# A change to a kernel

A Trainium2 kernel in Tile. Each change is traced through the code before it is run; then its result is given, and at the end why.

## The inputs

From the reference program:

~~~python
kernel_name = 'mk_macaron_d1_jaxref_r4_9d5a06'
~~~

The reference program's inputs, by name, type and shape:

~~~text
L0_attn_x: float32 [4, 1024, 256]
L0_attn_lnq_s: float32 [256]
L0_attn_lnq_b: float32 [256]
L0_attn_Wq: float32 [256, 1024]
L0_attn_bq: float32 [1024]
L0_attn_lnk_s: float32 [256]
L0_attn_lnk_b: float32 [256]
L0_attn_Wk: float32 [256, 1024]
L0_attn_bk: float32 [1024]
L0_attn_lnv_s: float32 [256]
L0_attn_lnv_b: float32 [256]
L0_attn_Wv: float32 [256, 1024]
L0_attn_bv: float32 [1024]
L0_attn_Wo: float32 [1024, 256]
L0_attn_bo: float32 [256]
L0_attn_lnm_s: float32 [256]
L0_attn_lnm_b: float32 [256]
L0_attn_W1: float32 [256, 512]
L0_attn_b1: float32 [512]
L0_attn_W2: float32 [512, 256]
L0_attn_b2: float32 [256]
L0_ffn_gate_W: float32 [256, 8]
L0_ffn_W1: float32 [8, 256, 128]
L0_ffn_b1: float32 [8, 128]
L0_ffn_W2: float32 [8, 128, 256]
L0_ffn_b2: float32 [8, 256]
L0_ffn_Ws1: float32 [256, 128]
L0_ffn_bs1: float32 [128]
L0_ffn_Ws2: float32 [128, 256]
L0_ffn_bs2: float32 [256]
L0_ffn_route_scale: float32 []
~~~

## The kernel

This version passes the check below.

~~~python
import math
import concourse.bass as bass
import concourse.tile as tile
from concourse import mybir, bass_isa
from concourse.masks import make_identity
F32 = mybir.dt.float32
F16 = mybir.dt.float16
I32 = mybir.dt.int32
AF = mybir.ActivationFunctionType
ALU = mybir.AluOpType
AX = mybir.AxisListType
PSUM = bass.MemoryType.PSUM
P = 128
D = 256
S = 1024
NT = S // P
H = 16
HD = 64
NPAIR = H // 2
E = 8
HID = 128
MH = 512
EPS = 1e-5
CX = 4.0
CXA = 0.125
CQK = 2.0
AQK = CXA * CQK
CV = 256.0
AV = CXA * CV
CWO = 32.0
CW1 = 32.0
CG = 16.0
CW2 = 32.0
NOSYNC = mybir.DependencyInfo(mybir.DependencyClass.NoSync, mybir.DependencyReason.DATA)
ORDER = (8, 0, 1, 2, 3, 4, 5, 6, 7)
BC = 0
KEEP = 1
SPL = 1
OD = 4
TQ = 0
BXF = 1
BWQ = 1
QG = 'sync'
QO = 'sync'
JL = 0.3
BX = 2
AHEAD = 1
KW = 8
FILL = 0.75
JOBS = (0.35, 0.35, 0.35, 0.1)
BLD = 2
BU = 2
BGB = 4
BH = 1
BAT = 2
PR = (0, 200, 50)
XP = 1
AP_ = 1
SY = 3
OY = 0
MY = 0
GELU_C = 0.044715
PN = 1
RB = 1
BWO = 1
HACT = (1,)
BPT = 3
BPK = 4
LT = 1
LV = 3
NV = 3
LM = 6
CM = 256.0
class Job:
    def __init__(self, prep, burst, second, after=None, dep=None):
        self.prep, self.burst, self.second = prep, burst, second
        self.after, self.dep, self.done = after, dep, False
class Kernel:
    def __init__(self, tc, a, nb):
        self.tc, self.nc, self.a, self.nb = tc, tc.nc, a, nb
        self.n = 0
        self.fill, self.owed = [], 0.0
        self.jobs, self.job_owed, self.runner, self.idle = [], 0.0, self.run_jobs(), True
        self.behind = None
        self.before, self.since, self.in_gelu = {}, {}, False
        self.held, self.kept = {}, []
        self.paced = []
    def tile(self, pool, shape, dt, tag, **kw):
        self.n += 1
        return pool.tile(shape, dt, tag=tag, name=f"{tag}_{self.n}", **kw)
    def S_(self):
        return self.tile(self.psS, [P, 1024], F32, "S")[:]
    def F_(self):
        return self.tile(self.psF, [P, 512], F32, "F")
    def run(self):
        tc = self.tc
        with tc.tile_pool(name="const", bufs=1) as self.cp, \
             tc.tile_pool(name="main", bufs=1) as self.mp, \
             tc.tile_pool(name="dram", bufs=1, space=bass.MemoryType.DRAM) as self.dp, \
             tc.tile_pool(name="psS", bufs=2, space=PSUM) as self.psS, \
             tc.tile_pool(name="psA", bufs=1, space=PSUM) as self.psA, \
             tc.tile_pool(name="psF", bufs=3, space=PSUM) as self.psF:
            self.x1d = [self.tile(self.dp, [S, D], F32, f"x1d{b}") for b in range(self.nb)]
            self.gd = self.tile(self.dp, [2 * self.nb, E, S], F32, "gd")
            self.av = self.tile(self.psA, [P, 512], F32, "av")
            self.xa, self.h, self.ln1, self.unbiased = {}, {}, {}, []
            with tc.tile_pool(name="setup", bufs=3) as self.sp:
                x0 = {i: self.load_x(0, i) for i in range(2)}
                ffn, rest = self.setup_ffn(), self.setup_attention()
                next(ffn)
                self.fronts = [self.front(b, x0 if b == 0 else None) for b in range(min(self.nb, 3))]
                self.jobs += self.fronts[0]
                for _ in self.jobs[0].prep:
                    pass
                self.finish(ffn)
                if AHEAD and self.nb > 1:
                    self.jobs += self.fronts[1]
                self.finish_jobs(self.fronts[0])
                self.finish(rest)
                self.add_bo()
            with tc.tile_pool(name="att", bufs=1) as self.ap:
                self.attention()
                self.drain()
                self.finish_jobs(self.jobs[:])
                self.finish_jobs(self.last)
    def push(self, rank, g):
        at = len(self.fill)
        while at and self.fill[at - 1][0] > rank:
            at -= 1
        self.fill.insert(at, (rank, g))
        return g
    def pump(self, budget, job_budget):
        self.owed += budget
        while self.owed > 0 and self.fill:
            self.step()
        self.owed = min(self.owed, 1.0)
        self.job_owed += job_budget
        while self.job_owed > 0 and not (self.idle and not self.jobs):
            self.job_step()
        self.job_owed = min(self.job_owed, 1.0)
    def step(self):
        item = self.fill[0]
        c = next(item[1], None)
        if c is None:
            self.fill.remove(item)
        else:
            self.owed -= c
    def job_step(self):
        self.job_owed -= next(self.runner)
    def run_jobs(self):
        last = None
        def prep_next():
            if self.jobs and (self.jobs[0].dep is None or self.jobs[0].dep.done):
                next(self.jobs[0].prep, None)
        def end():
            nonlocal last
            if last is not None:
                for c in last.after() if last.after else ():
                    yield c
                last.done = True
                last = None
        while True:
            if not self.jobs or (self.jobs[0].dep and not self.jobs[0].dep.done):
                yield from end()
            while not self.jobs:
                self.idle = True
                yield 0
            self.idle = False
            job = self.jobs.pop(0)
            for _ in job.prep:
                pass
            hp = self.tile(self.mp, [P, 2, E + 1, 512], F16, "hp", bufs=BH)
            for c in job.burst(hp):
                yield c
            yield from end()
            for t in range(4):
                for c in job.second(t, hp):
                    for _ in range(max(1, round(c * PN))):
                        prep_next()
                    yield c
            last = job
    def late(self, i, name):
        if name is not None:
            self.tc.add_manual_dep(i.ins, name, NOSYNC, reason="order")
    def tabled(self, out, in_, func, **kw):
        i = self.nc.scalar.activation(out, in_, func, **kw).ins
        gelu = func == AF.Gelu
        if gelu != self.in_gelu:
            self.before, self.since, self.in_gelu = self.since, {}, gelu
        for name in [self.since["last"]] if func != AF.Tanh and "last" in self.since else self.before.values():
            self.tc.add_manual_dep(i, name, NOSYNC, reason="table order")
        self.since[i.name if func == AF.Tanh else "last"] = i.name
    def drain(self, g=None):
        while self.fill and (g is None or any(x[1] is g for x in self.fill)):
            self.step()
    def finish_jobs(self, jobs):
        while not all(j.done for j in jobs):
            self.job_step()
    def finish(self, g):
        for _ in g:
            pass
    def split_w(self, src, scale, col, name, width):
        nc = self.nc
        C = src.shape[1]
        if name is None:
            hi = self.tile(self.sp, [P, C, width], F16, "sph", bufs=2)
            lo = self.tile(self.sp, [P, C, width], F16, "spl", bufs=2)
        else:
            hi = self.cp.tile([P, C, width], F16, tag=name + "h", name=name + "h")
            lo = self.cp.tile([P, C, width], F16, tag=name + "l", name=name + "l")
        eng = nc.gpsimd if C > 1 and width > E and SPL else nc.vector
        def go():
            for c in range(C):
                x = src[:, c, :]
                if col is None and eng is nc.vector:
                    nc.scalar.mul(hi[:, c, :], x, scale)
                    eng.scalar_tensor_tensor(lo[:, c, :], x, scale, hi[:, c, :], ALU.mult, ALU.subtract)
                else:
                    i = (eng.tensor_scalar(x, x, scale, None, ALU.mult) if col is None else
                         eng.tensor_scalar(x, x, col[:, c:c + 1], scale, ALU.mult, ALU.mult))
                    if eng is nc.vector:
                        self.late(i, self.held.get("router"))
                    nc.scalar.copy(hi[:, c, :], x)
                    eng.tensor_tensor(lo[:, c, :], x, hi[:, c, :], ALU.subtract)
                yield 0
        return hi, lo, go()
    def split_to(self, src, scale, col, dram, at):
        C, width = src.shape[1:]
        hi, lo, g = self.split_w(src, scale, col, None, width)
        yield from g
        for i, t in enumerate((hi, lo)):
            self.nc.sync.dma_start(dram[i, :, at:at + C * width].rearrange("p (c n) -> p c n", c=C), t[:])
    def split_now(self, *args):
        hi, lo, g = self.split_w(*args)
        for _ in g:
            pass
        return hi, lo
    def cols(self, ap, n, name):
        t = self.cp.tile([P, n], F32, tag=name, name=name)
        self.nc.sync.dma_start(t[:], ap.rearrange("(c p) -> p c", p=P), allow_slow_non_contiguous=True)
        return t
    def load_w(self, ap, c, width):
        t = self.tile(self.sp, [P, c, width], F32, "wload")
        self.nc.sync.dma_start(t[:], ap.rearrange("(c p) n -> p c n", p=P))
        return t
    def bias_cols(self, w, bcol, scale, base, name):
        nc = self.nc
        n = base.shape[1]
        out = self.cp.tile([P, n], F32, tag=name, name=name)
        ps = self.av[:, :P]
        for i in range(n):
            for kc in range(2):
                m = nc.tensor.matmul(ps[:, i:i + 1], w[:, kc, i * P:(i + 1) * P], bcol[:, kc:kc + 1],
                                     start=(kc == 0), stop=(kc == 1))
                if kc == 0:
                    self.late(m, self.held["gates"])
        nc.vector.tensor_tensor(out[:], ps[:, :n], base[:], ALU.add)
        nc.vector.tensor_scalar(out[:], out[:], scale, None, ALU.mult)
        return out
    def row_bcast(self, ap, n, name):
        t = self.cp.tile([P, n], F32, tag=name, name=name)
        self.nc.sync.dma_start(t[:], ap.rearrange("(o n) -> o n", o=1).broadcast_to([P, n]))
        return t
    def setup_ffn(self):
        nc, a, cp = self.nc, self.a, self.cp
        self.ident = cp.tile([P, P], F32, tag="ident", name="ident")
        make_identity(nc, self.ident[:])
        gw = self.tile(self.sp, [P, 2, E], F32, "gwl", bufs=1)
        nc.sync.dma_start(gw[:], a["gW"].rearrange("(c p) n -> p c n", p=P))
        self.rs = self.row_bcast(a["rs"], 1, "rs")
        self.mhalf = cp.tile([P, 4, 2], F32, tag="mhalf", name="mhalf")
        nc.gpsimd.memset(self.mhalf[:], -0.5)
        wf = self.tile(self.sp, [P, E + 1, 512], F32, "wf", bufs=1)
        for kc in range(2):
            nc.sync.dma_start(wf[:, :E, kc * HID:(kc + 1) * HID],
                              a["W1f"][:, kc * P:(kc + 1) * P, :].rearrange("e p h -> p e h"))
            nc.sync.dma_start(wf[:, E, kc * HID:(kc + 1) * HID], a["Ws1"][kc * P:(kc + 1) * P, :])
        self.b1 = cp.tile([P, E + 1], F32, tag="b1f", name="b1f")
        nc.sync.dma_start(self.b1[:, :E], a["b1f"].rearrange("e p -> p e"), allow_slow_non_contiguous=True)
        nc.sync.dma_start(self.b1[:, E:], a["bs1"].rearrange("(p o) -> p o", o=1), allow_slow_non_contiguous=True)
        nc.sync.dma_start(wf[:, :E, 2 * HID:], a["W2f"].rearrange("e p n -> p e n"))
        nc.sync.dma_start(wf[:, E, 2 * HID:], a["Ws2"])
        b2 = self.tile(self.sp, [E + 1, 1, D], F32, "b2f", bufs=1)
        nc.sync.dma_start(b2[:E, 0, :], a["b2f"])
        nc.sync.dma_start(b2[E:E + 1, 0, :], a["bs2"].rearrange("(o n) -> o n", o=1))
        self.gw = self.split_now(gw, CW1, None, "gw", E)
        self.rank = cp.tile([P, E, 4], F32, tag="rank", name="rank")
        nc.gpsimd.iota(self.rank[:], [[-1, E], [0, 4]], base=E, channel_multiplier=0,
                       allow_small_or_imprecise_dtypes=True)
        self.gt3 = cp.tile([P, S], F16, tag="gt3", name="gt3")
        self.b23 = cp.tile([P, D], F16, tag="b23", name="b23")
        nc.gpsimd.memset(self.gt3[:], 0.0)
        nc.gpsimd.memset(self.b23[:], 0.0)
        for r in (0, 64):
            nc.gpsimd.memset(self.gt3[r:r + E + 1, :], CG)
        yield 0
        self.wfs = cp.tile([P, E + 1, 2, 512], F16, tag="wfs", name="wfs")
        for e in range(E + 1):
            self.late(nc.scalar.mul(self.wfs[:, e, 0, :], wf[:, e, :], CW1), self.held["hi"])
            nc.vector.scalar_tensor_tensor(self.wfs[:, e, 1, :], wf[:, e, :], CW1, self.wfs[:, e, 0, :],
                                           ALU.mult, ALU.subtract)
        b2h = self.b23[:E + 1]
        nc.scalar.mul(b2h, b2[:, 0, :], CW2)
        nc.scalar.mul(self.b23[32:32 + E + 1], b2[:, 0, :], CW2)
        nc.vector.scalar_tensor_tensor(self.b23[64:64 + E + 1], b2[:, 0, :], CW2, b2h, ALU.mult, ALU.subtract)
    def setup_attention(self):
        nc, a, cp = self.nc, self.a, self.cp
        self.mk = cp.tile([P, 2, P], F16, tag="mk", name="mk")
        nc.gpsimd.memset(self.mk[:], 0.0)
        nc.gpsimd.memset(self.mk[0:1, 0, P - 1:P], -999.0)
        nc.gpsimd.memset(self.mk[0:1, 1, 0:1], 1.0)
        self.low = []
        for j in range(2):
            t = cp.tile([P, 2, S], F16, tag=f"low{j}", name=f"low{j}")
            r = 64 - 64 * j
            nc.gpsimd.memset(t[r:r + 64], 0.0)
            nc.gpsimd.memset(t[r:r + 1, 1, :], CM)
            nc.sync.dma_start(t[r + 1:r + 2, 1, S - P:], self.mk[0:1, 0, :])
            nc.sync.dma_start(t[r + 1:r + 2, 0, 0:P], self.mk[0:1, 1, :])
            self.low.append(t)
        self.V = []
        for i in range(NV):
            t = cp.tile([P, NT, 2, 129], F16, tag=f"V{i}", name=f"V{i}")
            nc.gpsimd.memset(t[:, :, :, 64:65], 1.0)
            self.V.append(t)
        yield 0
        self.wqd = self.tile(self.dp, [NPAIR, P, 3, 2, 2, P], F16, "wqd")
        self.bqkv = []
        for i, n in enumerate("qkv"):
            s = self.cols(a[f"ln{n}_s"], 2, f"ln{n}s")
            bc = self.cols(a[f"ln{n}_b"], 2, f"ln{n}b")
            base = self.cols(a[f"b{n}"], NPAIR, f"b{n}base")
            w = self.load_w(a[f"W{n}"], 2, H * HD)
            bias = self.bias_cols(w, bc, AQK if i < 2 else AV, base, f"bias{n}")
            yield 0
            hi, lo, g = self.split_w(w, CQK if i < 2 else CV, s, None, H * HD)
            yield from g
            for l, t in enumerate((hi, lo)):
                for kc in range(2):
                    nc.sync.dma_start(self.wqd[:, :, i, l, kc].rearrange("c p n -> p c n"),
                                      t[:, kc].rearrange("p (c n) -> p c n", c=NPAIR))
            self.bqkv.append(bias)
        self.wod = self.tile(self.dp, [2, P, 8 * D], F16, "wod")
        w = self.load_w(a["Wo"], 8, D)
        self.bo = self.row_bcast(a["bo"], D, "bo")
        bv = self.tile(self.sp, [P, NPAIR, P], F32, "bvb", bufs=1)
        nc.vector.tensor_copy(bv[:], self.bqkv[2][:].unsqueeze(2).to_broadcast([P, NPAIR, P]))
        ps = self.av[:, :D]
        for c in range(NPAIR):
            nc.tensor.matmul(ps, bv[:, c, :], w[:, c, :], start=(c == 0), stop=(c == NPAIR - 1))
        nc.vector.scalar_tensor_tensor(self.bo[:], ps, 1.0 / AV, self.bo[:], ALU.mult, ALU.add)
        yield from self.split_to(w, CWO, None, self.wod, 0)
        s = self.cols(a["lnm_s"], 2, "lnms")
        bc = self.cols(a["lnm_b"], 2, "lnmb")
        base = self.cols(a["b1"], 4, "b1base")
        w = self.load_w(a["W1"], 2, MH)
        self.mb1 = self.bias_cols(w, bc, 1.0, base, "mb1")
        hi, lo, g = self.split_w(w, CW1, s, "mw1", MH)
        yield from g
        self.mw1 = hi, lo
        w = self.load_w(a["W2"], 4, D)
        hi, lo, g = self.split_w(w, CW2, None, "mw2", D)
        yield from g
        self.mw2 = hi, lo
        self.mb2 = self.row_bcast(a["b2"], D, "mb2")
    def stats(self, x, mv, r, nb, twice=False):
        nc = self.nc
        for t in range(4):
            st = self.tile(self.mp, [P, 6], F32, "bst", bufs=2)
            nc.vector.bn_stats(st[:], x[:, t, :])
            nc.vector.bn_aggr(mv[:, t, :], st[:])
            if t % 2:
                yield 0
        k = 2 if twice else 1
        v = self.tile(self.mp, [P, 4, 2], F32, "var", bufs=2)[:, :, :k]
        c = 1.0 if twice else CX
        nc.gpsimd.tensor_scalar(v[:, :, 0], mv[:, :, 1], EPS, 1.0 / c ** 2, ALU.add, ALU.mult)
        if twice:
            nc.gpsimd.tensor_scalar(v[:, :, 1], mv[:, :, 1], (1.0 + EPS) / CXA ** 2, EPS ** 2 / CXA ** 2,
                                    ALU.mult, ALU.add)
        nc.gpsimd.tensor_tensor(r[:, :, :k], v, self.mhalf[:, :, :k], ALU.pow)
        nb = nb[:, :, :k]
        nc.gpsimd.tensor_tensor(nb, r[:, :, :k], mv[:, :, 0:1].to_broadcast([P, 4, k]), ALU.mult)
        nc.gpsimd.tensor_scalar(nb, nb, -1.0, 0.0, ALU.mult, ALU.add)
        yield 0
    def ln_tiles(self, name, bufs=2):
        return [self.tile(self.mp, [P, 4, 2], F32, name + n, bufs=bufs) for n in ("mv", "r", "nb")]
    def transposed(self, x, r, nb, xt, dma):
        nc = self.nc
        for g in range(0, 4, 2):
            xn = self.tile(self.mp, [P, 2, D], F32, "ld", bufs=BLD)
            for t in range(2):
                i = g + t
                nc.scalar.activation(xn[:, t, :], x[:, i, :], AF.Identity, bias=nb[:, i:i + 1], scale=r[:, i:i + 1])
            if dma:
                st = self.tile(self.mp, [P, 2, 2, D], F16, "xs", bufs=2)
                nc.scalar.copy(st[:, :, 0], xn[:])
                (nc.gpsimd if XP else nc.vector).tensor_tensor(st[:, :, 1], xn[:], st[:, :, 0], ALU.subtract)
                nc.sync.dma_start_transpose(xt[:, g:g + 2].rearrange("p t i c -> p (t i) c"),
                                            st[:].rearrange("p t i c -> p (t i c)"))
            else:
                ps = self.S_()[:, :512]
                pv = ps.rearrange("p (t k c) -> p t k c", t=2, k=2)
                for t in range(2):
                    for kc in range(2):
                        nc.tensor.transpose(pv[:, t, kc, :], xn[:, t, kc * P:(kc + 1) * P], self.ident[:])
                hi = nc.scalar.copy(xt[:, g:g + 2, 0:2, :], pv)
                lo = nc.vector.tensor_tensor(xt[:, g:g + 2, 2:4, :], pv, xt[:, g:g + 2, 0:2, :], ALU.subtract)
                if "lo" not in self.held and g:
                    self.held["hi"], self.held["lo"] = hi.ins.name, lo.ins.name
            yield 0
    def half_tile(self):
        return self.tile(self.mp, [P, 4, 4, P], F16, "xF", bufs=BXF)
    def mm(self, *args, start, **kw):
        i = self.nc.tensor.matmul(*args, start=start, **kw).ins
        if start and self.behind is not None:
            self.tc.add_manual_dep(i, self.behind, NOSYNC, reason="pace")
    def mm3(self, out, wh, wl, xh, xl, first=True, last=True):
        mm = self.mm
        mm(out, wh, xh, start=first, stop=False)
        mm(out, wh, xl, start=False, stop=False)
        mm(out, wl, xh, start=False, stop=last)
    def router(self, xt, slot, half, burst):
        nc, wk = self.nc, self.mp
        gh, gl = self.gw
        n = 4
        ps = self.S_() if burst else self.F_()
        for t in range(n):
            o = ps[:, t * E:(t + 1) * E]
            for kc in range(2):
                self.mm3(o, xt[:, t, kc, :], xt[:, t, 2 + kc, :], gh[:, kc, :], gl[:, kc, :],
                         first=(kc == 0), last=(kc == 1))
        scratch = self.av[:, 260:].rearrange("p (a b) -> p a b", b=4)
        def psum(i, k=E):
            return scratch[:, i:i + k].rearrange("p e t -> p t e")
        def sbuf(tag, k=E):
            return self.tile(wk, [P, k, n], F32, tag)[:].rearrange("p e t -> p t e")
        rank = self.rank[:].rearrange("p e t -> p t e")
        sc, eq, nxt, f, den, wt, g0 = psum(0), psum(8), psum(16), psum(24, 1), psum(25, 1), psum(26, 2), psum(32)
        self.tabled(sc, ps[:, :n * E].rearrange("p (t e) -> p t e", e=E), AF.Exp, scale=-1.0 / (CX * CW1))
        nc.vector.tensor_scalar(sc, sc, 1.0, None, ALU.add)
        nc.vector.reciprocal(sc, sc)
        nc.vector.tensor_scalar(sc, sc, self.rs[:], None, ALU.mult)
        yield 0
        tops = sbuf("tops", 2)
        ones = []
        cur = sc
        for i in range(2):
            nc.vector.tensor_reduce(tops[:, :, i:i + 1], cur, AX.X, ALU.max)
            nc.vector.tensor_tensor(eq, cur, tops[:, :, i:i + 1].to_broadcast([P, n, E]), ALU.is_equal)
            nc.vector.tensor_tensor(eq, eq, rank, ALU.mult)
            nc.vector.tensor_reduce(f, eq, AX.X, ALU.max)
            oh = sbuf(f"oh{i}")
            nc.vector.tensor_tensor(oh, rank, f.to_broadcast([P, n, E]), ALU.is_equal)
            ones.append(oh)
            if i == 0:
                nc.vector.scalar_tensor_tensor(nxt, oh, -1e30, sc, ALU.mult, ALU.add)
                cur = nxt
            yield 0
        nc.vector.tensor_reduce(den, tops, AX.X, ALU.add)
        nc.vector.reciprocal(den, den)
        nc.vector.tensor_scalar(den, den, CG, None, ALU.mult)
        nc.vector.tensor_tensor(wt, tops, den.to_broadcast([P, n, 2]), ALU.mult)
        g = sbuf("gates")
        nc.vector.tensor_tensor(g0, ones[0], wt[:, :, 0:1].to_broadcast([P, n, E]), ALU.mult)
        nc.vector.tensor_tensor(g, ones[1], wt[:, :, 1:2].to_broadcast([P, n, E]), ALU.mult)
        nc.vector.tensor_tensor(g, g, g0, ALU.add)
        yield 0
        gt = self.tile(wk, [E, 512], F32, "ld", bufs=BLD)
        ps = self.S_() if burst else self.F_()
        for t in range(4):
            last = nc.tensor.transpose(ps[:E, t * P:(t + 1) * P], g[:, t, :], self.ident[:])
        self.held.setdefault("gates", last.ins.name)
        o = slice(half * 512, half * 512 + 512)
        gp = ps[:E, :512]
        nc.scalar.copy(gt[:], gp)
        getattr(nc, QO).dma_start(self.gd[slot, :, o], gt[:])
        nc.scalar.copy(self.gt3[:E, o], gp)
        nc.scalar.copy(self.gt3[64:64 + E, o], gp)
        last = nc.vector.tensor_tensor(self.gt3[32:32 + E, o], gp, self.gt3[:E, o], ALU.subtract)
        self.held.setdefault("router", last.ins.name)
        yield 0
    def ffn(self, x, slot, half, burst, after, dep=None):
        nc, wk = self.nc, self.mp
        mm = self.mm
        xt = None
        def prep():
            nonlocal xt
            mv, r, nb = self.ln_tiles("f")
            yield from self.stats(x(), mv, r, nb)
            xt = self.half_tile()
            yield from self.transposed(x(), r[:, :, 0], nb[:, :, 0], xt, not burst)
            yield from self.router(xt, slot, half, burst)
        def burst(hp):
            hs = slice(half * 512, half * 512 + 512)
            for i, e in enumerate(ORDER):
                ps = self.F_()
                for kc in range(2):
                    ks = slice(kc * HID, (kc + 1) * HID)
                    self.mm3(ps[:].rearrange("p (t c) -> p t c", t=4), self.wfs[:, e, 0, ks], self.wfs[:, e, 1, ks],
                             xt[:, :, kc, :], xt[:, :, 2 + kc, :], first=(kc == 0), last=(kc == 1))
                u = ps[:]
                self.tabled(u, u, AF.Gelu, bias=self.b1[:, e:e + 1], scale=1.0 / (CX * CW1))
                if e == E:
                    nc.scalar.mul(hp[:, 0, e], u, CG)
                    nc.vector.scalar_tensor_tensor(hp[:, 1, e], u, CG, hp[:, 0, e], ALU.mult, ALU.subtract)
                    continue
                gb = self.tile(wk, [P, 512], F32, "gb", bufs=BGB)
                getattr(nc, QG).dma_start(gb[:], self.gd[slot, e, hs].unsqueeze(0).broadcast_to([P, 512]))
                nc.vector.tensor_tensor(u, u, gb[:], ALU.mult)
                nc.scalar.copy(hp[:, 0, e], u)
                nc.vector.tensor_tensor(hp[:, 1, e], u, hp[:, 0, e], ALU.subtract)
            yield BC
        def second(t, hp):
            acc = self.F_()[:, :D]
            ts = slice(t * P, (t + 1) * P)
            tg = slice(half * 512 + t * P, half * 512 + (t + 1) * P)
            for n, e in enumerate(ORDER):
                wh, wl = self.wfs[:, e, 0, 256:], self.wfs[:, e, 1, 256:]
                self.mm3(acc, hp[:, 0, e, ts], hp[:, 1, e, ts], wh, wl, first=(n == 0), last=False)
                if (n + 1) % SY == 0 and n < E:
                    yield .325 * SY
            self.mm(acc, self.gt3[:, tg], self.b23[:], start=False, stop=True)
            xs = x()[:, t, :]
            nc.vector.scalar_tensor_tensor(xs, acc, 0.5 / (CG * CW2), xs, ALU.mult, ALU.add)
            yield .325 * ((E + 1) % SY or SY)
        return Job(prep(), burst, second, after, dep)
    def half_of(self, a, half):
        return a[half * 512:half * 512 + 512].rearrange("(t p) d -> p t d", p=P)
    def load_x(self, b, half):
        x = self.tile(self.mp, [P, 4, D], F32, "x", bufs=BX)
        getattr(self.nc, QO).dma_start(x[:], self.half_of(self.a["x"][b], half))
        return x
    def front(self, b, xs=None):
        nc = self.nc
        self.ln1[b] = []
        xs = xs or {}
        def job(half):
            def x():
                if half not in xs:
                    xs[half] = self.load_x(b, half)
                return xs[half]
            def after():
                getattr(nc, QO).dma_start(self.half_of(self.x1d[b], half), x()[:])
                ln = self.ln_tiles("a", 6)
                self.ln1[b].append(ln)
                yield from self.stats(x(), *ln, True)
                if b == 0:
                    yield from self.front_ln(b, half, x())
            return self.ffn(x, 2 * b, half, b == 0, after=after)
        return [job(0), job(1)]
    def front_ln(self, b, half, x=None):
        nc, mp = self.nc, self.mp
        if half == 0:
            self.h[b] = self.tile(mp, [P, NT, D], F32, "h", bufs=2)
            self.xa[b] = self.tile(mp, [P, NT, 4, P], F16, "xA")
        hs = slice(half * 4, half * 4 + 4)
        h, xa = self.h[b][:, hs], self.xa[b][:, hs]
        if x is None:
            x = h
            getattr(nc, QO).dma_start(h, self.half_of(self.x1d[b], half))
        _, r, nb = self.ln1[b][half]
        yield from self.transposed(x, r[:, :, 1], nb[:, :, 1], xa, b > 0)
        for t in range(4):
            nc.gpsimd.tensor_scalar(h[:, t, :], x[:, t, :], r[:, t, 0:1], nb[:, t, 0:1], ALU.mult, ALU.add)
        self.unbiased.append(h)
        if b:
            self.add_bo()
        yield 0
    def add_bo(self):
        for h in self.unbiased:
            self.nc.gpsimd.tensor_tensor(h, h, self.bo[:].unsqueeze(1).to_broadcast([P, 4, D]), ALU.add)
        self.unbiased = []
    def project_qk(self, b, p):
        nc = self.nc
        xa = self.xa[b]
        if (b, p) not in self.wq:
            self.load_wq(b, p)
        w = self.wq[b, p]
        st = self.tile(self.ap, [P, 2, 2, S], F16, "qk", bufs=2)
        self.staged[b, p] = st
        for i in range(2):
            wh, wl, bias = w[:, i, 0], w[:, i, 1], self.bqkv[i]
            hi, lo = st[:, i, 0], st[:, i, 1]
            for g in range(2):
                o = slice(g * 512, g * 512 + 512)
                ps = self.F_()
                for kc in range(2):
                    self.mm3(ps[:].rearrange("p (t c) -> p t c", t=4), wh[:, kc], wl[:, kc],
                             xa[:, g * 4:g * 4 + 4, kc, :], xa[:, g * 4:g * 4 + 4, 2 + kc, :],
                             first=(kc == 0), last=(kc == 1))
                nc.scalar.activation(hi[:, o], ps[:], AF.Identity, bias=bias[:, p:p + 1], scale=1.0)
                nc.vector.scalar_tensor_tensor(lo[:, o], ps[:], bias[:, p:p + 1], hi[:, o], ALU.add, ALU.subtract)
                yield 1.3
    def load_wq(self, b, p):
        w = self.tile(self.mp, [P, 3, 2, 2, P], F16, "wq", bufs=BWQ)
        self.nc.sync.dma_start(w[:], self.wqd[p])
        self.wq[b, p] = w
    def stack(self, b, p, j):
        dma = self.nc.sync.dma_start
        st = self.staged[b, p]
        own, other = slice(j * 64, j * 64 + 64), slice(64 - j * 64, 128 - j * 64)
        AC = self.tile(self.ap, [P, 2, S], F16, "AC", bufs=2)
        low = self.low[j]
        parts = st[own].rearrange("p i l s -> p (i l) s")
        dma(AC[own], st[own, :, 0])
        dma(AC[other], parts[:, 1:3])
        dma(low[own], parts[:, 0:4:3])
        self.stacks[b, p, j] = AC, low
    def project_v(self, b, p):
        nc = self.nc
        xa = self.xa[b]
        V = self.V[(b * NPAIR + p) % NV]
        w = self.wq.pop((b, p))
        wh, wl = w[:, 2, 0], w[:, 2, 1]
        for g in range(2):
            ps = self.F_()
            for t in range(4):
                for kc in range(2):
                    self.mm3(ps[:, t * P:(t + 1) * P], xa[:, g * 4 + t, kc, :], xa[:, g * 4 + t, 2 + kc, :], wh[:, kc], wl[:, kc],
                             first=(kc == 0), last=(kc == 1))
            src = ps[:].rearrange("p (t j d) -> p t j d", t=4, j=2)
            vs = V[:, g * 4:g * 4 + 4]
            nc.scalar.copy(vs[:, :, :, 0:64], src)
            nc.vector.tensor_tensor(vs[:, :, :, 65:129], src, vs[:, :, :, 0:64], ALU.subtract)
            yield 1.4
    def att_transposed(self, b, p, att):
        nc = self.nc
        st = self.tile(self.ap, [P, 2, S], F16, "pk", bufs=BPK)
        av = att[:].rearrange("p t d -> p (t d)")
        nc.scalar.copy(st[:, 0], av)
        (nc.gpsimd if AP_ else nc.vector).tensor_tensor(st[:, 1], av, st[:, 0], ALU.subtract)
        aT = self.tile(self.ap, [P, 2, S], F16, "aT", bufs=BAT)
        nc.sync.dma_start_transpose(aT[:].rearrange("p i (t c) -> p (i t) c", c=P), st[:].rearrange("p i k -> p (i k)"))
        self.aT[b, p] = aT[:, 0], aT[:, 1]
        yield 0.3
    def maxima(self, i):
        nc, ap = self.nc, self.ap
        mm = nc.tensor.matmul
        b, p, j = self.heads[i // NT]
        t = i % NT
        AC, low = self.stacks[b, p, j]
        qs = slice(t * P, (t + 1) * P)
        ps = self.S_()
        for h in range(2):
            hs = slice(h * 512, h * 512 + 512)
            mm(ps[:, hs], AC[:, 0, qs], AC[:, 1, hs], start=True, stop=(h == 0 or t > 0), skip_group_check=True)
        if t == 0:
            mm(ps[:, S - P:], self.mk[:, 1, :], self.mk[:, 0, :], start=False, stop=True, skip_group_check=True)
        if t % 4 == 0:
            self.mx = self.tile(ap, [P, 4], F32, "mx", bufs=2)
        nc.vector.tensor_reduce(self.mx[:, t % 4:t % 4 + 1], ps, AX.X, ALU.max, negate=True)
        if t % 4 == 3:
            tp = self.F_()
            nc.tensor.transpose(tp[:4, :P], self.mx[:], self.ident[:])
            row = self.tile(ap, [4, P], F16, "mrow", bufs=2)
            nc.vector.tensor_scalar(row[:], tp[:4, :P], 1.0 / CM, None, ALU.mult)
            r = 64 - 64 * j
            to = low[r:r + 1, 0, (t - 3) * P:(t + 1) * P]
            nc.sync.dma_start(to.rearrange("o (t c) -> o t c", c=P), row[:])
    def scores(self, i):
        nc, ap = self.nc, self.ap
        mm = nc.tensor.matmul
        AC, low = self.stacks[self.heads[i // 8]]
        qs = slice(i % 8 // 4 * 512, i % 8 // 4 * 512 + 512)
        ps = self.S_()
        for c in range(2):
            k = i % 4 * 2 + c
            ks, o = slice(k * P, (k + 1) * P), ps[:, c * 512:c * 512 + 512]
            mm(o, low[:, 1, ks], low[:, 0, qs], start=True, stop=False, skip_group_check=True)
            mi = mm(o, AC[:, 1, ks], AC[:, 0, qs], start=False, stop=True, skip_group_check=True)
        self.paced.append(mi.ins.name)
        pt = self.tile(ap, [P, S], F32, "pt", bufs=BPT)
        self.tabled(pt[:], ps, AF.Exp)
        self.live[i] = pt
    def turned(self, i):
        nc = self.nc
        pt = self.live[i]
        pk = self.tile(self.ap, [P, 2, S], F16, "pk", bufs=BPK)
        if HACT[i % len(HACT)]:
            nc.scalar.copy(pk[:, 0], pt[:])
        else:
            nc.vector.tensor_copy(pk[:, 0], pt[:])
        nc.gpsimd.tensor_tensor(pk[:, 1], pt[:], pk[:, 0], ALU.subtract)
        self.live[i] = pk
    def values(self, i):
        nc, ap = self.nc, self.ap
        mm = nc.tensor.matmul
        b, p, j = self.heads[i // 8]
        half, n = i % 8 // 4, i % 4
        pk = self.live.pop(i)
        V = self.V[(b * NPAIR + p) % NV]
        avt = self.av[:, :260].rearrange("p (t d) -> p t d", t=4)
        for t in range(4):
            o = avt[:, t]
            for c in range(2):
                ps = slice(c * 512 + t * P, c * 512 + (t + 1) * P)
                v = V[:, n * 2 + c, j, :]
                mm(o[:, 0:65], pk[:, 0, ps], v[:, 0:65], start=(n == 0 and c == 0 and t == 0), stop=False,
                   skip_group_check=True)
                mm(o[:, 0:64], pk[:, 0, ps], v[:, 65:129], start=False, stop=False, skip_group_check=True)
                mm(o[:, 0:65], pk[:, 1, ps], v[:, 0:65], start=False, stop=(n == 3 and c == 1), skip_group_check=True)
        if n == 3:
            if j == 0 and half == 0:
                self.att[b, p] = self.tile(ap, [P, NT, P], F32, "at")
            rc = self.tile(ap, [P, 4], F32, "rc", bufs=2)
            nc.vector.reciprocal(rc[:], avt[:, :, 64])
            nc.vector.tensor_tensor(self.att[b, p][:, half * 4:half * 4 + 4, j * 64:j * 64 + 64], avt[:, :, 0:64],
                                    rc[:].unsqueeze(2).to_broadcast([P, 4, 64]), ALU.mult)
    def attention(self):
        self.staged, self.stacks, self.aT, self.live, self.att, self.wq = {}, {}, {}, {}, {}, {}
        pairs = [(b, p) for b in range(self.nb) for p in range(NPAIR)]
        self.heads = [(b, p, j) for b, p in pairs for j in range(2)]
        N = len(self.heads) * 8
        fronts, backs = dict(enumerate(self.fronts)), {}
        self.owed = self.job_owed = 0.0
        later = []
        qk, pv = {}, {}
        def ahead(i):
            q, s = divmod(i, 16)
            if q < len(pairs):
                b, p = pairs[q]
                if s == 0:
                    if p == 0 and b > 0:
                        self.finish_jobs(fronts[b])
                        if b - 2 in backs:
                            self.finish_jobs(backs[b - 2])
                        self.push(1, self.front_ln(b, 0))
                        self.push(1, self.front_ln(b, 1))
                    qk[q] = self.push(1, self.project_qk(b, p))
                    pv[q] = self.push(1, self.project_v(b, p))
                if s == 15:
                    self.drain(pv[q])
            q, s = divmod(i - 16, 16)
            if 0 <= q < len(pairs):
                if s in (0, 8):
                    self.stack(*pairs[q], s // 8)
            m = i - 17
            if 0 <= m < N:
                with self.tc.high_priority(offset=PR[1]):
                    self.maxima(m)
        A = 17 + LM
        for i in range(A):
            if i == 1:
                self.drain(pv[0])
            ahead(i)
        for k in range(2 if AHEAD else 1, min(3, self.nb)):
            self.jobs += fronts[k]
        for i in range(N + LV):
            if i < N:
                b = self.heads[i // 8][0]
            ahead(i + A)
            if 0 <= i - LT < N:
                with self.tc.high_priority(offset=PR[0]):
                    self.turned(i - LT)
            if i < N:
                with self.tc.high_priority(offset=PR[1]):
                    self.scores(i)
            self.behind = self.paced[max(0, min(i, N - 1) - KW)]
            self.pump(FILL, JOBS[b % len(JOBS)] if i < N - 16 else JL)
            if 0 <= i - LV < N:
                b, p, j = self.heads[(i - LV) // 8]
                with self.tc.high_priority(offset=PR[2]):
                    self.values(i - LV)
                if (i - LV) % 8 == 7 and j == 1:
                    self.push(0, self.att_transposed(b, p, self.att.pop((b, p))))
                    if p % 2:
                        later.append((i + OD, b, p))
            if later and (i >= later[0][0] or i == N + LV - 1):
                _, b, p = later.pop(0)
                self.push(2, self.outproj(b, p - 1))
                if p == NPAIR - 1:
                    backs[b] = self.back(b)
                    self.push(2, self.queue(backs[b], b))
                    if b + 3 < self.nb:
                        fronts[b + 3] = self.front(b + 3)
                        self.push(2, self.queue(fronts[b + 3]))
    def outproj(self, b, p):
        nc, mp = self.nc, self.mp
        h = self.h[b]
        w = self.tile(mp, [P, 2, 2, D], F16, "wo", bufs=BWO)
        getattr(nc, QO).dma_start(w[:], self.wod[:, :, p * D:p * D + 2 * D].rearrange("i p (c n) -> p i c n", c=2))
        aT = [self.aT.pop((b, p + c)) for c in range(2)]
        for g in range(4):
            ps = self.F_()
            for t in range(2):
                ts = slice((g * 2 + t) * P, (g * 2 + t + 1) * P)
                for c in range(2):
                    self.mm3(ps[:, t * D:(t + 1) * D], aT[c][0][:, ts], aT[c][1][:, ts], w[:, 0, c], w[:, 1, c],
                             first=(c == 0), last=(c == 1))
                if t == 0 and OY:
                    yield 0.65
            hv = h[:, g * 2:g * 2 + 2, :].rearrange("p t d -> p (t d)")
            nc.vector.scalar_tensor_tensor(hv, ps[:], 1.0 / (AV * CWO), hv, ALU.mult, ALU.add)
            yield 0.65 if OY else 1.3
    def queue(self, jobs, b=None):
        if b == self.nb - 2:
            self.kept = jobs[-KEEP:]
            jobs = jobs[:-KEEP]
        elif b == self.nb - 1 and self.kept:
            jobs = jobs[:2] + self.kept + jobs[2:]
        self.jobs += jobs
        yield 0
    def back(self, b):
        nc, mp = self.nc, self.mp
        h = self.h[b]
        burst = b == self.nb - 1
        def half_h(half):
            return lambda: h[:, half * 4:half * 4 + 4]
        def after(half):
            getattr(nc, QO).dma_start(self.half_of(self.a["out"][b], half), half_h(half)())
            yield 0
        m = [self.mlp(b, half, half_h(half)(), burst) for half in range(2)]
        self.last = [self.ffn(half_h(half), 2 * b + 1, half, burst, lambda half=half: after(half), m[half])
                     for half in range(2)]
        return m + self.last
    def mlp(self, b, half, h, burst):
        nc, mp = self.nc, self.mp
        w1h, w1l = self.mw1
        w2h, w2l = self.mw2
        xt = None
        def prep():
            nonlocal xt
            mv, r, nb = self.ln_tiles("f")
            yield from self.stats(h, mv, r, nb)
            xt = self.half_tile()
            yield from self.transposed(h, r[:, :, 0], nb[:, :, 0], xt, not burst)
            for g in range(0, 4, 2):
                y = self.tile(mp, [P, 2, D], F32, "ld", bufs=BLD)
                getattr(nc, QO).dma_start(y[:], self.half_of(self.x1d[b], half)[:, g:g + 2])
                hv = h[:, g:g + 2, :]
                nc.gpsimd.tensor_tensor(hv, hv, y[:], ALU.add)
                nc.gpsimd.tensor_tensor(hv, hv, self.mb2[:].unsqueeze(1).to_broadcast([P, 2, D]), ALU.add)
                yield 0
        def burst(hp):
            for c in range(4):
                cs = slice(c * P, (c + 1) * P)
                ps = self.F_()
                for kc in range(2):
                    self.mm3(ps[:].rearrange("p (t c) -> p t c", t=4), w1h[:, kc, cs], w1l[:, kc, cs],
                             xt[:, :, kc, :], xt[:, :, 2 + kc, :], first=(kc == 0), last=(kc == 1))
                v = self.tile(mp, [P, 512], F32, "u", bufs=BU)[:]
                u = ps[:]
                nc.scalar.activation(u, u, AF.Identity, bias=self.mb1[:, c:c + 1], scale=1.0 / (CX * CW1))
                nc.scalar.activation(v, u, AF.Square)
                nc.vector.scalar_tensor_tensor(v, v, 1.0 / GELU_C, u, ALU.add, ALU.mult)
                self.tabled(v, v, AF.Tanh, scale=GELU_C * math.sqrt(2.0 / math.pi))
                nc.vector.scalar_tensor_tensor(u, v, 1.0, u, ALU.add, ALU.mult)
                nc.scalar.mul(hp[:, 0, c], u, CG / 2)
                nc.vector.scalar_tensor_tensor(hp[:, 1, c], u, CG / 2, hp[:, 0, c], ALU.mult, ALU.subtract)
                yield MY
        def second(t, hp):
            acc = self.F_()[:, :D]
            ts = slice(t * P, (t + 1) * P)
            for c in range(4):
                self.mm3(acc, hp[:, 0, c, ts], hp[:, 1, c, ts], w2h[:, c, :], w2l[:, c, :],
                         first=(c == 0), last=(c == 3))
            hv = h[:, t, :]
            nc.vector.scalar_tensor_tensor(hv, acc, 1.0 / (CG * CW2), hv, ALU.mult, ALU.add)
            yield 1.3
        return Job(prep(), burst, second)
_MAP = {"x": "L0_attn_x", "gW": "L0_ffn_gate_W", "W1f": "L0_ffn_W1", "b1f": "L0_ffn_b1", "W2f": "L0_ffn_W2",
        "b2f": "L0_ffn_b2", "Ws1": "L0_ffn_Ws1", "bs1": "L0_ffn_bs1", "Ws2": "L0_ffn_Ws2", "bs2": "L0_ffn_bs2",
        "rs": "L0_ffn_route_scale"}
for _n in ("lnq_s", "lnq_b", "Wq", "bq", "lnk_s", "lnk_b", "Wk", "bk", "lnv_s", "lnv_b", "Wv", "bv", "Wo", "bo",
           "lnm_s", "lnm_b", "W1", "b1", "W2", "b2"):
    _MAP[_n] = "L0_attn_" + _n
def kernel(**inputs):
    import numpy as _np
    import concourse.bacc as _bacc
    from concourse.bass_utils import run_bass_kernel_spmd as _run
    nc = _bacc.Bacc("TRN2", target_bir_lowering=False, num_devices=1)
    arrays, aps = {}, {}
    for short, name in _MAP.items():
        v = _np.ascontiguousarray(inputs[name])
        if v.ndim == 0:
            v = v.reshape(1)
        arrays[f"in_{name}_dram"] = v
        aps[short] = nc.dram_tensor(f"in_{name}_dram", v.shape, mybir.dt.from_np(v.dtype), kind="ExternalInput").ap()
    shape = arrays["in_L0_attn_x_dram"].shape
    aps["out"] = nc.dram_tensor("out_0_dram", shape, F32, kind="ExternalOutput").ap()
    with tile.TileContext(nc, schedule_with_timeline_sim=True) as tc:
        Kernel(tc, aps, shape[0]).run()
    r = _run(nc, [arrays], core_ids=[0])
    return r.results[0]["out_0_dram"]
~~~

## The check

Each version is built for the chip and then run in the instruction-level simulator with its race detector on. The run must end, and the outputs must be finite and agree with the reference within bounds. A version can fail by a data race, a semaphore race, a deadlock, NaN or inf, wrong values, a read of memory that it has not written, or a refusal by the build. The simulator fills memory that was never written with NaN and refuses most reads of bytes that still belong to an earlier tile. Tile gives a tile its slot at its first write; tiles of one tag take their slots in the order in which the code first writes them, while other ready work may be reordered; a deadlock over slots is found when the kernel is built.

## Change 1, to the kernel above

~~~diff
--- before.py
+++ after.py
@@ -49,8 +49,8 @@
 FILL = 0.75
 JOBS = (0.35, 0.35, 0.35, 0.1)
 BLD = 2
-BU = 2
-BGB = 4
+BU = 3
+BGB = 3
 BH = 1
 BAT = 2
 PR = (0, 200, 50)
@@ -115,8 +115,9 @@
                 self.finish(ffn)
                 if AHEAD and self.nb > 1:
                     self.jobs += self.fronts[1]
+                self.job_step()
+                self.finish(rest)
                 self.finish_jobs(self.fronts[0])
-                self.finish(rest)
                 self.add_bo()
             with tc.tile_pool(name="att", bufs=1) as self.ap:
                 self.attention()
@@ -293,12 +294,23 @@
         nc.gpsimd.memset(self.b23[:], 0.0)
         for r in (0, 64):
             nc.gpsimd.memset(self.gt3[r:r + E + 1, :], CG)
+        self.sel = cp.tile([P, E, P], F16, tag="sel", name="sel")
+        nc.gpsimd.memset(self.sel[:], 0.0)
+        for r in (0, 32):
+            nc.gpsimd.affine_select(out=self.sel[:], in_=self.sel[:], compare_op=ALU.not_equal, fill=1.0, base=-r,
+                                    pattern=[[-1, E], [0, P]], channel_multiplier=1)
         yield 0
         self.wfs = cp.tile([P, E + 1, 2, 512], F16, tag="wfs", name="wfs")
-        for e in range(E + 1):
-            self.late(nc.scalar.mul(self.wfs[:, e, 0, :], wf[:, e, :], CW1), self.held["hi"])
-            nc.vector.scalar_tensor_tensor(self.wfs[:, e, 1, :], wf[:, e, :], CW1, self.wfs[:, e, 0, :],
-                                           ALU.mult, ALU.subtract)
+        for e in ORDER:
+            hi, lo = (self.wfs[:, e, k, :2 * HID] for k in range(2))
+            nc.scalar.mul(hi, wf[:, e, :2 * HID], CW1)
+            nc.vector.scalar_tensor_tensor(lo, wf[:, e, :2 * HID], CW1, hi, ALU.mult, ALU.subtract)
+        for e in ORDER:
+            hi, lo = (self.wfs[:, e, k, 2 * HID:] for k in range(2))
+            w = wf[:, e, 2 * HID:]
+            self.late(nc.scalar.mul(hi, w, CW2), self.held["hi"])
+            nc.gpsimd.tensor_scalar(w, w, CW2, 1.0, ALU.mult, ALU.mult)
+            nc.gpsimd.tensor_tensor(lo, w, hi, ALU.subtract)
         b2h = self.b23[:E + 1]
         nc.scalar.mul(b2h, b2[:, 0, :], CW2)
         nc.scalar.mul(self.b23[32:32 + E + 1], b2[:, 0, :], CW2)
@@ -420,17 +432,17 @@
         mm(out, wh, xh, start=first, stop=False)
         mm(out, wh, xl, start=False, stop=False)
         mm(out, wl, xh, start=False, stop=last)
-    def router(self, xt, slot, half, burst):
+    def router(self, xt, slot, half, spread):
         nc, wk = self.nc, self.mp
         gh, gl = self.gw
         n = 4
-        ps = self.S_() if burst else self.F_()
+        ps = self.S_() if spread else self.F_()
         for t in range(n):
             o = ps[:, t * E:(t + 1) * E]
             for kc in range(2):
                 self.mm3(o, xt[:, t, kc, :], xt[:, t, 2 + kc, :], gh[:, kc, :], gl[:, kc, :],
                          first=(kc == 0), last=(kc == 1))
-        scratch = self.av[:, 260:].rearrange("p (a b) -> p a b", b=4)
+        scratch = ps[:, 512 if spread else 256:][:, :256].rearrange("p (a b) -> p a b", b=4)
         def psum(i, k=E):
             return scratch[:, i:i + k].rearrange("p e t -> p t e")
         def sbuf(tag, k=E):
@@ -466,15 +478,17 @@
         nc.vector.tensor_tensor(g, ones[1], wt[:, :, 1:2].to_broadcast([P, n, E]), ALU.mult)
         nc.vector.tensor_tensor(g, g, g0, ALU.add)
         yield 0
-        gt = self.tile(wk, [E, 512], F32, "ld", bufs=BLD)
-        ps = self.S_() if burst else self.F_()
+        if not spread:
+            gt = self.tile(wk, [E, 512], F32, "ld", bufs=BLD)
+        ps = self.S_() if spread else self.F_()
         for t in range(4):
             last = nc.tensor.transpose(ps[:E, t * P:(t + 1) * P], g[:, t, :], self.ident[:])
         self.held.setdefault("gates", last.ins.name)
         o = slice(half * 512, half * 512 + 512)
         gp = ps[:E, :512]
-        nc.scalar.copy(gt[:], gp)
-        getattr(nc, QO).dma_start(self.gd[slot, :, o], gt[:])
+        if not spread:
+            nc.scalar.copy(gt[:], gp)
+            getattr(nc, QO).dma_start(self.gd[slot, :, o], gt[:])
         nc.scalar.copy(self.gt3[:E, o], gp)
         nc.scalar.copy(self.gt3[64:64 + E, o], gp)
         last = nc.vector.tensor_tensor(self.gt3[32:32 + E, o], gp, self.gt3[:E, o], ALU.subtract)
@@ -483,14 +497,14 @@
     def ffn(self, x, slot, half, burst, after, dep=None):
         nc, wk = self.nc, self.mp
         mm = self.mm
-        xt = None
+        xt, spread = None, burst
         def prep():
             nonlocal xt
             mv, r, nb = self.ln_tiles("f")
             yield from self.stats(x(), mv, r, nb)
             xt = self.half_tile()
-            yield from self.transposed(x(), r[:, :, 0], nb[:, :, 0], xt, not burst)
-            yield from self.router(xt, slot, half, burst)
+            yield from self.transposed(x(), r[:, :, 0], nb[:, :, 0], xt, False)
+            yield from self.router(xt, slot, half, spread)
         def burst(hp):
             hs = slice(half * 512, half * 512 + 512)
             for i, e in enumerate(ORDER):
@@ -499,15 +513,21 @@
                     ks = slice(kc * HID, (kc + 1) * HID)
                     self.mm3(ps[:].rearrange("p (t c) -> p t c", t=4), self.wfs[:, e, 0, ks], self.wfs[:, e, 1, ks],
                              xt[:, :, kc, :], xt[:, :, 2 + kc, :], first=(kc == 0), last=(kc == 1))
-                u = ps[:]
-                self.tabled(u, u, AF.Gelu, bias=self.b1[:, e:e + 1], scale=1.0 / (CX * CW1))
+                u = self.tile(wk, [P, 512], F32, "u", bufs=BU)[:] if spread else ps[:]
+                self.tabled(u, ps[:], AF.Gelu, bias=self.b1[:, e:e + 1], scale=1.0 / (CX * CW1))
                 if e == E:
                     nc.scalar.mul(hp[:, 0, e], u, CG)
                     nc.vector.scalar_tensor_tensor(hp[:, 1, e], u, CG, hp[:, 0, e], ALU.mult, ALU.subtract)
                     continue
-                gb = self.tile(wk, [P, 512], F32, "gb", bufs=BGB)
-                getattr(nc, QG).dma_start(gb[:], self.gd[slot, e, hs].unsqueeze(0).broadcast_to([P, 512]))
-                nc.vector.tensor_tensor(u, u, gb[:], ALU.mult)
+                if spread:
+                    if e % 2 == 0:
+                        two = self.S_()
+                    gb = two[:, e % 2 * 512:e % 2 * 512 + 512]
+                    nc.tensor.matmul(gb, self.sel[:, e, :], self.gt3[:, hs], start=True, stop=True)
+                else:
+                    gb = self.tile(wk, [P, 512], F32, "gb", bufs=BGB)[:]
+                    getattr(nc, QG).dma_start(gb, self.gd[slot, e, hs].unsqueeze(0).broadcast_to([P, 512]))
+                nc.vector.tensor_tensor(u, u, gb, ALU.mult)
                 nc.scalar.copy(hp[:, 0, e], u)
                 nc.vector.tensor_tensor(hp[:, 1, e], u, hp[:, 0, e], ALU.subtract)
             yield BC
@@ -824,7 +844,7 @@
             mv, r, nb = self.ln_tiles("f")
             yield from self.stats(h, mv, r, nb)
             xt = self.half_tile()
-            yield from self.transposed(h, r[:, :, 0], nb[:, :, 0], xt, not burst)
+            yield from self.transposed(h, r[:, :, 0], nb[:, :, 0], xt, False)
             for g in range(0, 4, 2):
                 y = self.tile(mp, [P, 2, D], F32, "ld", bufs=BLD)
                 getattr(nc, QO).dma_start(y[:], self.half_of(self.x1d[b], half)[:, g:g + 2])
~~~

### Trace

1. The diff, in order.
 - `BU` 2→3 and `BGB` 4→3: slots of SBUF tags "u" and "gb".
 - `run`: one `job_step()`, then `finish(rest)`, then `finish_jobs(fronts[0])`.
 - `setup_ffn`: new const tile `sel` [128,8,128] fp16, with memset and two `affine_select`. The `wfs` loop is split into W1 columns (ACT, DVE) and W2 columns (ACT, GpSimd, in place on `wf`).
 - `router`: the scratch leaves `self.av[:, 260:]` for the router's own S or F tile; `gt` and `gd` are written only if not `spread`.
 - `ffn`: `transposed` always takes the PE path. If `spread`, `u` is an SBUF tile and the gate broadcast is a matmul of `sel` and `gt3` into an S tile.
 - `mlp`: `transposed` also takes the PE path always.

2. Run order. `for _ in self.jobs[0].prep` ends job 0's prep and sets `held["hi"]`, `held["gates"]` and `held["router"]`. `finish(ffn)` then writes `wfs`. `job_step()` enters `run_jobs`, pops job 0, creates `hp` and runs `burst` up to its single `yield BC`, so all nine experts are issued. It reads `wfs`, `b1`, `sel`, `gt3` and `xt`, each written earlier in the code. `finish(rest)` needs `held["gates"]` in `bias_cols`, which is set. `add_bo` still comes after `self.bo`. No moved name is read before it is written.

3. Could a third "x" tile block with `BX = 2`? `fronts[1][0]` first calls `x()` during the second phase of job 1. `yield from end()`, which runs job 0's `after`, stands before `for t in range(4)`. So x0[0] has had its last access in code order. The same holds for x0[1] one job later.

4. `wfs` split. ORDER is 8,0..7, so all nine entries are visited twice. Columns 0:256 are hi = fp16(32w) and lo = 32w − hi. For columns 256:512, ACT writes hi from the unscaled `w`, then `nc.gpsimd.tensor_scalar(w, w, CW2, 1.0, ...)` rescales, then lo = w − hi. The overwrite of `w` follows ACT's read in code, and Tile tracks that. All operands are SBUF, so GpSimd can access them. CW1 = CW2 = 32, so the values do not change.

5. `sel`. The kept condition is p − e − r ≠ 0, so 1.0 is filled at p = e and p = 32 + e for every column. For e=0: rows 0 and 32; e=3: 3 and 35; e=7: 7 and 39. Does the constant row CG at partition 8, or 72, leak in? Neither is selected. `gt3` has the fp16 gates in rows 0:8 and the remainder in rows 32:40, so the product is hi + lo of the gate times CG on all 128 output partitions. `gd` carried that same scale. Rows 64:72 repeat hi and are not selected. Every row of `gt3` and `sel` was memset, so no NaN enters the K=128 contraction.

6. Can `gt3[:, hs]` be overwritten before the burst reads it? Job 0 uses columns 0:512, and job 1's router writes 512:1024 during job 0's second phase. The next half-0 router runs in job 1's second phase, after job 0 ended. At the end the order is m0, m1, kept (half 1), last0, last1; last1's router runs during last0's second phase, after kept's use of half 1. This closes by code order plus Tile's tracking.

7. PSUM matmul `gb`. For e=8 the loop continues before `two`. For e=0, `two` is a fresh S tile and gb is 0:512, one 2 KiB bank; e=1 takes 512:1024, the next bank; e=2 takes a new tile; e=7 ends in the second bank of the fourth. Each matmul has start and stop, 512 fp32. The multiply has `u` in SBUF and `gb` in PSUM, so the limit of one PSUM tensor input per VectorE instruction, which the Trainium skill's PSUM page gives, is kept. The non-spread multiply has u in PSUM and gb in SBUF, also one.

8. Router scratch. Spread: columns 512:768 of a 1024-wide S tile; otherwise 256:512 of an F tile. With b=4 there are 64 groups, and the highest used is 32+8=40. Logits occupy 0:32. Each scratch field (`sc`, `eq`, `f`, `nxt`, `den`, `wt`, `g0`) has an instruction that writes it before its first read. No matmul with start follows in that tile, and a start clears `has_written` bits, not the data, anyway. DVE operand pairs are the same mix of PSUM and SBUF as the views `oh`, `tops` and `rank` demand.

9. Does the longer life of the router's tile deadlock the slots? F has 3. Across yields live at most one `acc` of `second` and one router tile, since only `jobs[0].prep` is advanced. `project_qk`, `project_v`, `outproj`, `tp` of `maxima` and mlp's `ps` all finish their reads before a yield, so they share the third slot. The router's second F tile is written after the last read of `g0` from the first. Tiles in the third slot depend only on earlier code. No cycle forms.

10. S has 2. A spread router holds one across yields. `front_ln`'s transposes for batch 0 hold one briefly. Spread jobs run in setup or after the attention loop: the last `later` entry is popped at i = N+LV−1, so `scores` and `maxima` are finished by then. Non-spread prep now takes S inside the attention loop through `transposed`, where the two readers (ACT copy, DVE subtract) come before the yield. `two` has no yield in its life. This closes too.

11. Layout of the PE path against the DMA path. The DMA orders `xt[:, t]` as hi k0, hi k1, lo k0, lo k1. `pv` is t, k, c, copied to 0:2 and subtracted into 2:4. Same layout. `xs` is still used by `front_ln` for b > 0.

12. SBUF. Growth is sel 2048 + u 2048 − gb 2048 = 2 KiB. Attention phase: const ≈55,712, main ≈82,208, att ≈66,176, total ≈204,100 B, against about 208 KiB = 212,992 B. The margin is near 8.9 KB. The setup pool, ≈64,600 B, is smaller than att.

13. `gd` is now unwritten for spread slots 0 and 2·nb−1. Its only reader is in the non-spread branch, whose router writes the same slot and half. No unwritten read. The avoided `av` scratch also drops a link between the router and `values`.

14. Forecast: no fault was met. The riskiest new access is `nc.tensor.matmul(gb, self.sel[:, e, :], self.gt3[:, hs], ...)`; it is closed by the memsets of all rows and by the router's row writes at 0:8 and 32:40 before each burst. Slot pressure on F is the remaining doubt, closed by two held tiles against three slots. The version should pass.

Verdict before the run: it passes the check (chance of passing: 88 in 100).

### Result

The version passed the check. It also gave the right result on a Trainium2 chip.

## Why change 1 passed

A near version produced NaN or inf:

~~~text
NonfiniteError: gd_5_76 has 65536 nan elements, 100%
~~~

From that version to this one:

~~~diff
--- before.py
+++ after.py
@@ -433,9 +433,9 @@
         mm(out, wh, xl, start=False, stop=False)
         mm(out, wl, xh, start=False, stop=last)
-    def router(self, xt, slot, half, burst):
+    def router(self, xt, slot, half, spread):
         nc, wk = self.nc, self.mp
         gh, gl = self.gw
         n = 4
-        ps = self.S_() if burst else self.F_()
+        ps = self.S_() if spread else self.F_()
         for t in range(n):
             o = ps[:, t * E:(t + 1) * E]
@@ -443,5 +443,5 @@
                 self.mm3(o, xt[:, t, kc, :], xt[:, t, 2 + kc, :], gh[:, kc, :], gl[:, kc, :],
                          first=(kc == 0), last=(kc == 1))
-        scratch = ps[:, 512 if burst else 256:][:, :256].rearrange("p (a b) -> p a b", b=4)
+        scratch = ps[:, 512 if spread else 256:][:, :256].rearrange("p (a b) -> p a b", b=4)
         def psum(i, k=E):
             return scratch[:, i:i + k].rearrange("p e t -> p t e")
@@ -479,7 +479,7 @@
         nc.vector.tensor_tensor(g, g, g0, ALU.add)
         yield 0
-        if not burst:
+        if not spread:
             gt = self.tile(wk, [E, 512], F32, "ld", bufs=BLD)
-        ps = self.S_() if burst else self.F_()
+        ps = self.S_() if spread else self.F_()
         for t in range(4):
             last = nc.tensor.transpose(ps[:E, t * P:(t + 1) * P], g[:, t, :], self.ident[:])
@@ -487,5 +487,5 @@
         o = slice(half * 512, half * 512 + 512)
         gp = ps[:E, :512]
-        if not burst:
+        if not spread:
             nc.scalar.copy(gt[:], gp)
             getattr(nc, QO).dma_start(self.gd[slot, :, o], gt[:])
@@ -504,6 +504,6 @@
             yield from self.stats(x(), mv, r, nb)
             xt = self.half_tile()
-            yield from self.transposed(x(), r[:, :, 0], nb[:, :, 0], xt, not burst)
-            yield from self.router(xt, slot, half, burst)
+            yield from self.transposed(x(), r[:, :, 0], nb[:, :, 0], xt, False)
+            yield from self.router(xt, slot, half, spread)
         def burst(hp):
             hs = slice(half * 512, half * 512 + 512)
@@ -845,5 +845,5 @@
             yield from self.stats(h, mv, r, nb)
             xt = self.half_tile()
-            yield from self.transposed(h, r[:, :, 0], nb[:, :, 0], xt, not burst)
+            yield from self.transposed(h, r[:, :, 0], nb[:, :, 0], xt, False)
             for g in range(0, 4, 2):
                 y = self.tile(mp, [P, 2, D], F32, "ld", bufs=BLD)
~~~

The danger is in `ffn`, a rule of Python: the parameter `burst` and the nested `def burst(hp)` share one local name. When `prep` runs, `burst` is the function, always true. `xt, spread = None, burst` runs before that `def`, so `spread` keeps the bool, and both the gate writer and the gate reader test it.

The near version called `self.router(xt, slot, half, burst)` from `prep`. Inside the router, `if not burst:` was then false for every job, so `dma_start(self.gd[slot, :, o], gt[:])` was never issued. No differing hunk touches the expert loop or the line that sets `spread`, so its non-spread branch still read `self.gd[slot, e, hs]`.

The message fits exactly. `gd_5` is the fifth tile, after four `x1d` tiles, so `nb` is 4; the read of `self.gd[slot, e, hs]`, broadcast to `[P, 512]`, covers 128 × 512 = 65536 elements, 100% NaN. The simulator fills unwritten memory with NaN.

Here slots 0 and 7 stay unwritten, but only spread jobs use them, and those take `self.sel` and `self.gt3`. The kernel before the change had the same shadowing; there the `gd` write was unconditional, which protected it. Its `not burst` was already false in both `prep` bodies, so the literal `False` keeps the old path.

The trace in hindsight. Step 13 decided it: the reader and writer of `gd` go by one condition, and slots 0 and 2·nb−1 = 7 are the unread ones. It did not note why `spread` is a bool, namely that it is bound before `def burst(hp)`.

Step 10 is false in "Non-spread prep now takes S inside the attention loop through `transposed`": the old `not burst` tested a function and was already false, so that prep took S before too. What moved is the non-spread router, from S to F, which step 9 does cover. Step 11 compares with a DMA path that neither `prep` took before.

The pass settles the F-slot doubt of step 14 for the build. The sums of step 12 recount to about 204,100 bytes.

To carry over. When a change makes a DRAM write conditional on a flag, check what the name is bound to at the time the closure runs, and that the reader's branch tests the same value; here a nested `def` had rebound the parameter.
